# A change to a kernel

A Trainium2 kernel in raw Bass. Each change is traced through the code before it is run; then its result is given, and at the end why.

## The inputs

The reference program's inputs, by name, type and shape:

~~~text
x: float32 [16, 256, 512]
ctx_2048: float32 [16, 256, 512]
L0_attn_qkv_w: float32 [3072, 512]
L0_attn_qkv_b: float32 [3072]
L0_attn_out_w: float32 [512, 2048]
L0_attn_out_b: float32 [512]
L0_attn_sinks: float32 [32]
L0_xattn_ssm_kernel: float32 [32, 512]
L0_xattn_D: float32 [32]
L0_ffn_factors: float32 [8, 512, 512]
L0_ffn_bias: float32 [512]
~~~

## The kernel

This version passes the check below. Parts that the changes do not touch are left out, as marked.

~~~python
import math
from contextlib import ExitStack
import numpy as np
import concourse.bass as bass
from concourse import mybir
F32 = mybir.dt.float32
F32R = mybir.dt.float32r
ALU = mybir.AluOpType
ACT = mybir.ActivationFunctionType
AX = mybir.AxisListType
P = 128
B, T, D = 16, 256, 512
NT = T // P
KD = D // P
HD = 64
NKV, QM = 8, 4
NH = NKV * QM
GS = NKV // 2
GW = (QM + 2) * HD
RW = (QM + 1) * HD
SM_SCALE = 1.0 / math.sqrt(HD)
MASKED = 1.0e30
CHUNK = 2 * (QM + 2) * HD
EPS = 1e-5
SK = P + T
CH, CD = 32, 8
RANK = 8
NPAIR = CD * (CD + 1) // 2
BG = 8
NBG = B // BG
NY = BG * NPAIR
PADW = P + D
def rope_tables():
    theta, scaling, alpha, beta, icl = 150000.0, 32.0, 1.0, 32.0, 256
    half = HD // 2
    freq = theta ** (np.arange(0, HD, 2, dtype=np.float32) / HD)
    conc = 0.1 * math.log(scaling) + 1.0
    low = half * math.log(icl / (beta * 2 * math.pi)) / math.log(theta)
    high = half * math.log(icl / (alpha * 2 * math.pi)) / math.log(theta)
    ramp = np.clip((np.arange(half, dtype=np.float32) - low) / (high - low), 0.0, 1.0)
    mask = 1.0 - ramp
    inv = 1.0 / (scaling * freq) * (1.0 - mask) + 1.0 / freq * mask
    ang = np.outer(np.arange(T, dtype=np.float32), inv)
    cos = (np.cos(ang) * conc).astype(np.float32)
    sin = (np.sin(ang) * conc).astype(np.float32)
    key = np.stack([np.concatenate([cos, cos], axis=1), np.concatenate([-sin, sin], axis=1)], axis=1)
    tab = np.stack([-SM_SCALE * key] * QM + [key], axis=2).astype(np.float32)
    return np.ascontiguousarray(tab.reshape(NT, P, 2 * (QM + 1) * HD).transpose(1, 0, 2))
def score_masks():
    q, k = np.arange(P)[:, None], np.arange(P)[None, :]
    same = np.where(k > q, MASKED, 0.0)
    before = np.where(k <= q, MASKED, 0.0)
    return np.concatenate([same, before, same], axis=1).astype(np.float32)
def wait_apart(eng, passed, *waits):
    for s, v in waits:
        if not isinstance(v, int) or v > 0:
            eng.wait_ge(s, v)
    eng.sem_inc(passed, 1)
def attention_part(nc, x, wqkv, bqkv, wout, bout, sinks, rope, masks, ident, factors, ssm_pad, dcoef,
                   x1_dram, q2_dram, pad_dram, fsum):
    part_dram = nc.dram_tensor("x_part_rows", [B, T, D], F32).ap()
    wq_dram = nc.dram_tensor("w_split", [GS, 2, P, KD * GW], F32).ap()
    wo_dram = nc.dram_tensor("wo_split", [GS, 2, P, 2 * D], F32).ap()
    with ExitStack() as ctx:
        def sb(name, shape, dt=F32):
            return ctx.enter_context(nc.sbuf_tensor(name, shape, dt))
        def ps(name):
            return ctx.enter_context(nc.psum_tensor(name, [P, 512], F32))
        def sem(name):
            return ctx.enter_context(nc.semaphore(name))
        wh = sb("wh", [P, GS, KD, GW], F32R)
        wl = sb("wl", [P, GS, KD, GW], F32R)
        woh = sb("woh", [P, GS, 2, D], F32R)
        wol = sb("wol", [P, GS, 2, D], F32R)
        bias_sb = sb("bias_sb", [P, GS, GW])
        bo_sb = sb("bo_sb", [P, D])
        sink_sb = sb("sink_sb", [P, NH])
        rope_sb = sb("rope_sb", [P, NT, 2, QM + 1, HD])
        mask_sb = sb("mask_sb", [P, SK])
        id_sb = sb("id_sb", [P, P])
        x_in = sb("x_in", [P, NT, D])
        xn = sb("xn", [P, NT, D])
        xTh = sb("xTh", [P, 2, NT, KD, P], F32R)
        xTl = sb("xTl", [P, 2, NT, KD, P], F32R)
        stats = sb("stats", [P, NT, 6])
        mv = sb("mv", [P, NT, 2])
        veps = sb("veps", [P, NT])
        rstd = sb("rstd", [P, NT])
        mhalf = sb("mhalf", [P, NT])
        qk = sb("qk", [P, 2, QM + 1, HD])
        m1 = sb("m1", [P, 2, QM + 1, HD])
        m2 = sb("m2", [P, 2, QM + 1, HD])
        qr = sb("qr", [P, 2, QM + 2, HD])
        vv = sb("vv", [P, NKV, NT, HD])
        qT = sb("qT", [P, 2, 3, T])
        pr = sb("pr", [P, 4, 2, SK])
        mx = sb("mx", [P, 4, 2 * NT])
        sk = sb("sk", [P, 4, 2 * NT])
        es = sb("es", [P, 4, 2 * NT])
        ac = sb("ac", [P, 4, 2 * NT])
        pT = sb("pT", [P, 2, 2, SK])
        den = sb("den", [P, 4, 2 * NT])
        rden = sb("rden", [P, 4, 2 * NT])
        oTh = sb("oTh", [P, 4, NT, 2, P], F32R)
        oTl = sb("oTl", [P, 4, NT, 2, P], F32R)
        xb = sb("xb", [P, NT, D])
        x1 = sb("x1", [P, NT, D])
        work = sb("work", [P, 3 * CHUNK])
        x1n = work[:, 0:NT * D].rearrange("p (t d) -> p t d", t=NT)
        x1T = work[:, NT * D:2 * NT * D].rearrange("p (c t) -> p c t", c=KD)
        st2 = sb("st2", [P, NT, 6])
        mv2 = sb("mv2", [P, NT, 2])
        ve2 = sb("ve2", [P, NT])
        rs2 = sb("rs2", [P, NT])
        tap0 = sb("tap0", [CH, 2])
        wP = ps("wP")
        tP = ps("tP")
        sP = [ps("sP0"), ps("sP1")]
        pP = ps("pP")
        vP = ps("vP")
        oP = [ps("oP0"), ps("oP1")]
        c_in = sem("c_in")
        id_in = sem("id_in")
        mask_landed = sem("mask_landed")
        passed = sem("passed")
        raw_in = [sem(f"raw_in{i}") for i in range(3)]
        hi_done = sem("hi_done")
        lo_done = sem("lo_done")
        spill = sem("spill")
        w_in = [sem(f"w_in{g}") for g in range(GS)]
# ... lines 131 to 146 left out
        qk_ready = sem("qk_ready")
        v_ready = sem("v_ready")
        m_ready = sem("m_ready")
        qr_ready = sem("qr_ready")
        qt_done = sem("qt_done")
        qt_evac = sem("qt_evac")
        s_done = sem("s_done")
        masked = sem("masked")
        sk_ready = sem("sk_ready")
        es_ready = sem("es_ready")
        pt_done = sem("pt_done")
        pt_evac = sem("pt_evac")
        pv_done = sem("pv_done")
        den_ready = sem("den_ready")
        rden_ready = sem("rden_ready")
        pn_ready = sem("pn_ready")
        ot_hi = sem("ot_hi")
        ot_lo = sem("ot_lo")
        out_done = sem("out_done")
        xb_ready = sem("xb_ready")
        x1_ready = sem("x1_ready")
        ln2_chain = sem("ln2_chain")
        ve2_ready = sem("ve2_ready")
        rs2_ready = sem("rs2_ready")
        x1n_ready = sem("x1n_ready")
# ... lines 172 to 174 left out
        x1t_stored = sem("x1t_stored")
        block = ctx.enter_context(nc.Block())
        NCONST = 4
        NM, HM = 2 * B // 2, B // 2
        def chunks(gs):
            return [("qkv", g, i) for g in gs for i in range(2)] + [("out", g, i) for g in gs for i in range(2)]
        first_chunks, second_chunks = chunks(range(GS)), chunks(range(GS, NKV))
        NF = len(first_chunks)
        def raw_of(c):
            kind, g, i = c
            if kind == "qkv":
                return wqkv[:, i * 2:i * 2 + 2, g, :], 2 * GW
            return wout[:, 2 * g + i, :], D
        def placed(c, w, wo):
            kind, g, i = c
            if kind == "qkv":
                return w[:, g % GS, i * 2:i * 2 + 2, :].rearrange("p c n -> p (c n)")
            return wo[:, g % GS, i, :]
        FIRST_PEELED = 4
        def first_of(k):
            return range(min(FIRST_PEELED + 2 * k, NF), min(FIRST_PEELED + 2 * k + 2, NF))
        def second_step(n):
            return divmod((NF - FIRST_PEELED) // 2 + n, 16)
        def second_of(number, k):
            return [n for n in range(len(second_chunks)) if second_step(n) == (number, k)]
        def wait(eng, s, value):
            if isinstance(value, int) and value <= 0:
                return
            eng.wait_ge(s, value)
        class Body:
            def __init__(self, m, sweep, number=None):
                self.m, self.sweep, self.number = m, sweep, number
                self.first = number == 0
                self.drain = number == NM
                self.joint = number == HM
            def here(self, p, lag):
                n = p - lag
                return not (self.first and n < 0) and not (self.drain and n >= 0)
            def old_sweep(self):
                return 0 if self.joint else self.sweep
        def bodies(eng, body):
            body(Body(0, 0, 0))
            body(Body(1, 0, 1))
            with eng.Fori(2, HM - 1) as m:
                body(Body(m, 0))
            body(Body(HM - 1, 0, HM - 1))
            body(Body(HM, 1, HM))
            body(Body(HM + 1, 1, HM + 1))
            with eng.Fori(HM + 2, NM - 1) as m:
                body(Body(m, 1))
            body(Body(NM - 1, 1, NM - 1))
            body(Body(NM, 1, NM))
        def x_next(y, p, j):
            return p % 4 in (1, 2) and j == 0 and not (y.drain or y.number == NM - 1 and p >= 4)
        def rows(a, b):
            return a[b].rearrange("(t p) d -> p t d", p=P)
        @block.sync
        def _(sp):
            sp.dma_start(x_in[:], rows(x, 0)).then_inc(x_landed, 16)
            sp.dma_start(id_sb[:], ident).then_inc(id_in, 16)
            def load_raw(n, c):
                src, width = raw_of(c)
                dst = work[:, (n % 3) * CHUNK:(n % 3) * CHUNK + width]
                if c[0] == "qkv":
                    dst = dst.rearrange("p (c n) -> p c n", c=2)
                sp.dma_start(dst, src).then_inc(raw_in[n % 3], 16)
            for n, c in enumerate(first_chunks):
                if n == 2:
                    sp.dma_start(bias_sb[:].rearrange("p g n -> p (g n)"), bqkv[0:GS * GW].partition_broadcast(P)).then_inc(c_in, 16)
                    sp.dma_start(rope_sb[:].rearrange("p t a m d -> p t (a m d)"), rope).then_inc(c_in, 16)
                if n == 4:
                    sp.dma_start(mask_sb[:], masks).then_inc(mask_landed, 16)
                    sp.dma_start(sink_sb[:], sinks.partition_broadcast(P)).then_inc(c_in, 16)
                    sp.dma_start(bo_sb[:], bout.partition_broadcast(P)).then_inc(c_in, 16)
# ... lines 249 to 258 left out
            def split_loads(n):
                sp.wait_ge(lo_done, NF + n)
                load_raw(3 * (NF + n), second_chunks[n])
            def split_stores(n):
                kind, g, i = second_chunks[n]
                width = raw_of(second_chunks[n])[1]
                dst = (wq_dram if kind == "qkv" else wo_dram)[g - GS]
                sp.wait_ge(hi_done, NF + n + 1)
                sp.wait_ge(lo_done, NF + n + 1)
                for part in range(2):
                    sp.dma_start(dst[part][:, i * width:(i + 1) * width],
                                 work[:, (part + 1) * CHUNK:(part + 1) * CHUNK + width]).then_inc(spill, 16)
            def body(y):
# ... lines 272 to 279 left out
                if y.first:
                    sp.wait_ge(xn_ready, 6)
                    sp.dma_start(x_in[:], rows(x, 3)).then_inc(x_landed, 16)
                    return
                if y.number == 1:
                    sp.wait_ge(tap_added, 1)
# ... lines 286 to 313 left out
        def _(pe):
# ... lines 315 to 341 left out
            def x_transposes(v, j):
                pe.wait_ge(xn_ready, 2 * v + j + 1)
                for c in range(KD):
                    last = pe.transpose(tP[:, c * P:(c + 1) * P], xn[:, j, c * P:(c + 1) * P], id_sb[:])
                last.then_inc(xt_done, 1)
            def qkv(y, p, j):
                h = 16 * y.m + 2 * p + j
                v = 2 * y.m + p // 4
                g = p % GS
                if p % 4 == 0:
                    pe.wait_ge(xt_lo, 2 * v + j + 1)
                if y.first and p < GS:
                    pe.wait_ge(lo_done, 2 * p + 2)
                if y.joint and p < GS:
                    pe.wait_ge(w_in[p], 48)
                wait(pe, qk_ready, h)
                wait(pe, v_ready, h)
                steps = [(xTh, wh), (xTl, wh), (xTh, wl)]
                for c in range(KD):
                    for n, (a, w) in enumerate(steps):
                        last = pe.matmul(wP[:, 0:GW], a[:, p // 4, j, c, :], w[:, g, c, :],
                                         start=(c == 0 and n == 0), stop=(c == KD - 1 and n == 2))
                last.then_inc(qkv_done, 1)
            def q_transposes(y, p, j):
                h = 16 * y.m + 2 * (p - 1) + j
                pe.wait_ge(qr_ready, h + 1)
                tp_free(y, p, j, "middle")
                for c in range(3):
                    last = pe.transpose(tP[:, c * P:(c + 1) * P],
                                        qr[:, j, 2 * c:2 * c + 2, :].rearrange("p a d -> p (a d)"), id_sb[:])
                last.then_inc(qt_done, 1)
            def scores(y, p, j):
                h = 16 * y.m + 2 * (p - 2) + j
                s = p % 2
                pe.wait_ge(qt_evac, h - j + 2)
                wait(pe, masked, h)
                for t in range(NT):
                    for a in range(2):
                        r = slice(a * HD, a * HD + HD)
                        k0 = t * P
                        last = pe.matmul(sP[a][:, k0:P + 2 * k0], qT[r, s, j, t * P:(t + 1) * P],
                                         qT[r, s, 2, 0:(t + 1) * P], start=True, stop=True)
                last.then_inc(s_done, 1)
            def p_transposes(y, p, j, a):
                h = 16 * y.m + 2 * (p - 3) + j
                pe.wait_ge(pn_ready, 2 * h + a + 1)
                wait(pe, pt_evac, 2 * h + a)
                for c in range(3):
                    last = pe.transpose(pP[:, c * P:(c + 1) * P], pr[:, (2 * p + 2 + j) % 4, a, c * P:(c + 1) * P], id_sb[:])
                last.then_inc(pt_done, 1)
            def pv(y, u, j):
                h = 16 * y.m + 2 * u + j
                s = j % 2
                vu = vv[:, u % NKV]
                pe.wait_ge(pt_evac, 2 * h + 2)
                pe.wait_ge(v_ready, h - j + 2)
                wait(pe, ot_lo, h)
                for k in range(NT):
                    for a in range(2):
                        last = pe.matmul(vP[a * HD:(a + 1) * HD, k * P:T], vu[:, k, :],
                                         pT[:, s, a, 2 * k * P:2 * P + k * P], start=(k == 0), stop=(k == 1))
                last.then_inc(pv_done, 1)
            def out_projection(y, p, j):
                u = 8 * y.m + p - 5
                g = (p - 5) % GS
                pe.wait_ge(ot_lo, 2 * u + 2)
                if y.first:
# ... lines 409 to 423 left out
            def x1_transposes(y, p, j):
                pe.wait_ge(x1n_ready, 4 * y.m - 4 + 2 * (p // 4) - 2 * B + j + 1)
                tp_free(y, p, j, "first" if j else "last")
                for c in range(KD):
                    last = pe.transpose(tP[:, c * P:(c + 1) * P], x1n[:, j, c * P:(c + 1) * P], id_sb[:])
                last.then_inc(x1t_done, 1)
            x_transposes(0, 0)
            pe.wait_ge(xt_lo, 1)
            x_transposes(0, 1)
            def body(y):
                for p in range(8):
                    for j in range(2):
                        if y.here(p, 3):
                            p_transposes(y, p, j, 0)
                        if not y.drain:
                            qkv(y, p, j)
                        if p % 4 == 3 and j == 1 and y.old_sweep():
                            x1_transposes(y, p, j)
                        if y.here(p, 3):
                            p_transposes(y, p, j, 1)
                        if y.here(p, 1):
                            q_transposes(y, p, j)
                        if y.here(p, 2):
                            scores(y, p, j)
                        if x_next(y, p, j):
                            tp_free(y, p, j, "last")
                            x_transposes(2 * y.m + p // 4 + 1, p % 4 - 1)
                        if p % 4 == 3 and j == 0 and y.old_sweep():
                            x1_transposes(y, p, j)
                        u, jj = (p - 4, 1) if j == 0 else (p - 3, 0)
                        if y.here(u, 0):
                            pv(y, u, jj)
                        if y.here(p, 5):
                            out_projection(y, p, j)
            bodies(pe, body)
        @block.scalar
        def _(act):
            def split_high(n, src, dst):
                act.copy(dst, src).then_inc(hi_done, 1)
            def second_high(n):
                width = raw_of(second_chunks[n])[1]
                act.wait_ge(raw_in[0], 16 * ((NF + 2) // 3 + n + 1))
                wait(act, spill, 32 * n)
                if n == 0:
                    act.wait_ge(lo_done, NF)
                split_high(n, work[:, 0:width], work[:, CHUNK:CHUNK + width].bitcast(F32R))
            def reload(g):
                act.wait_ge(qkv_done, 16 * (HM - 1) + 2 * (4 + g) + 2)
                act.wait_ge(v_ready, 16 * (HM - 1) + 2 * (4 + g) + 2)
                act.wait_ge(spill, 32 * len(second_chunks))
                act.dma_start(wh[:, g].rearrange("p c n -> p (c n)").bitcast(F32), wq_dram[g, 0]).then_inc(w_in[g], 16)
                act.dma_start(wl[:, g].rearrange("p c n -> p (c n)").bitcast(F32), wq_dram[g, 1]).then_inc(w_in[g], 16)
                act.dma_start(bias_sb[:, g], bqkv[(GS + g) * GW:(GS + g + 1) * GW].partition_broadcast(P)).then_inc(w_in[g], 16)
            def reload_out(g):
                act.wait_ge(out_done, 16 * (HM - 1) + 2 * (4 + g) + 2)
                act.dma_start(woh[:, g].rearrange("p c n -> p (c n)").bitcast(F32), wo_dram[g, 0]).then_inc(wo_in[g], 16)
                act.dma_start(wol[:, g].rearrange("p c n -> p (c n)").bitcast(F32), wo_dram[g, 1]).then_inc(wo_in[g], 16)
            def x_high(v, s, j):
                act.wait_ge(xt_done, 2 * v + j + 1)
                wait(act, qkv_done, 8 * v - 8)
                act.copy(xTh[:, s, j], tP[:, 0:D].rearrange("p (c t) -> p c t", c=KD)).then_inc(xt_hi, 1)
            def q_evac(y, p, j):
                h = 16 * y.m + 2 * (p - 1) + j
                act.wait_ge(qt_done, h + 1)
                wait(act, s_done, h - j - 2)
                act.copy(qT[:, (p - 1) % 2, :, j * P:(j + 1) * P],
                         tP[:, 0:3 * P].rearrange("p (c t) -> p c t", c=3)).then_inc(qt_evac, 1)
            def exps(y, p, j):
                h = 16 * y.m + 2 * (p - 2) + j
                s = (2 * p + j) % 4
                act.wait_ge(masked, h + 1)
                wait(act, den_ready, h - 3)
                for a in range(2):
                    for t in range(NT):
                        cols = slice(t * P, P + 2 * t * P)
                        i = 2 * a + t
                        act.activation(pr[:, s, a, cols], pr[:, s, a, cols], ACT.Exp, bias=mx[:, s, i:i + 1],
                                       scale=-1.0, accum_out=ac[:, s, i:i + 1])
                act.wait_ge(sk_ready, h + 1)
                act.activation(es[:, s, :], sk[:, s, :], ACT.Exp).then_inc(es_ready, 1)
            def p_evac(y, p, j, a):
                h = 16 * y.m + 2 * (p - 3) + j
                act.wait_ge(pt_done, 2 * h + a + 1)
                if a == 0:
                    wait(act, pv_done, h - 1)
                act.copy(pT[:, j, a, :], pP[:, 0:SK]).then_inc(pt_evac, 1)
            def o_high(y, u, j):
                h = 16 * y.m + 2 * u + j
                act.wait_ge(pv_done, h + 1)
                wait(act, out_done, h - j - 6)
                act.copy(oTh[:, u % 4, :, j, :], vP[:, 0:T].rearrange("p (t n) -> p t n", t=NT)).then_inc(ot_hi, 1)
            def x1_evac(y, p, j):
                n = 4 * y.m - 4 + 2 * (p // 4) - 2 * B + j
                act.wait_ge(x1t_done, n + 1)
                wait(act, x1t_stored, 8 * (n - j))
                act.copy(x1T[:, :, j * P:(j + 1) * P], tP[:, 0:D].rearrange("p (c t) -> p c t", c=KD)).then_inc(x1t_evac, 1)
            def first_high(n):
                width = raw_of(first_chunks[n])[1]
                act.wait_ge(raw_in[n % 3], 16 * (n // 3 + 1))
                split_high(n, work[:, (n % 3) * CHUNK:(n % 3) * CHUNK + width], placed(first_chunks[n], wh, woh))
            for n in range(FIRST_PEELED):
                first_high(n)
                if n < NT:
                    x_high(0, 0, n)
            def body(y):
                for p in range(8):
                    for j in range(2):
                        if y.here(p, 3):
                            p_evac(y, p, j, 0)
                        if p % 4 == 3 and j == 1 and y.old_sweep():
                            x1_evac(y, p, j)
                        if y.here(p, 3):
                            p_evac(y, p, j, 1)
                        if y.here(p, 1):
                            q_evac(y, p, j)
                        if x_next(y, p, j):
                            x_high(2 * y.m + p // 4 + 1, (p // 4 + 1) % 2, p % 4 - 1)
                        if p % 4 == 3 and j == 0 and y.old_sweep():
                            x1_evac(y, p, j)
                        u, jj = (p - 4, 1) if j == 0 else (p - 3, 0)
                        if y.here(u, 0):
                            o_high(y, u, jj)
                        if y.here(p, 2):
                            exps(y, p, j)
                        if y.first:
# ... lines 549 to 560 left out
        def _(pool):
            pool.memset(mhalf[:], -0.5).then_inc(mhalf_set, 1)
            pool.wait_ge(mhalf_set, 1)
            def power(src, dst, ready, done, n):
                pool.wait_ge(ready, n)
                pool.tensor_tensor(dst[:], src[:], mhalf[:], ALU.pow).then_inc(done, 1)
            def cos_sin_parts(y, p, j):
                h = 16 * y.m + 2 * p + j
                pool.wait_ge(qk_ready, h + 1)
                wait(pool, qr_ready, h - 1)
                pool.tensor_tensor(m1[:, j], qk[:, j], rope_sb[:, j, 0], ALU.mult)
                half = HD // 2
                for s in range(2):
                    d, o = s * half, (1 - s) * half
                    last = pool.tensor_tensor(m2[:, j, :, d:d + half], qk[:, j, :, o:o + half],
                                              rope_sb[:, j, 1, :, d:d + half], ALU.mult)
                last.then_inc(m_ready, 1)
            def sinks_shifted(y, p, j):
                h = 16 * y.m + 2 * (p - 2) + j
                s = (2 * p + j) % 4
                sweep = 0 if y.joint and p < 2 else y.sweep
                head = QM * (GS * sweep + (p - 2) % GS) + 2 * j
                pool.wait_ge(masked, h + 1)
                pool.tensor_tensor(sk[:, s, :].rearrange("p (a t) -> p a t", a=2), mx[:, s, :].rearrange("p (a t) -> p a t", a=2),
                                   sink_sb[:, head:head + 2].unsqueeze(2).broadcast_to([P, 2, NT]), ALU.add).then_inc(sk_ready, 1)
            power(veps, rstd, ve_ready, rstd_ready, 1)
            pool.wait_ge(c_in, 16 * NCONST)
            def body(y):
                for p in range(8):
                    for j in range(2):
# ... lines 591 to 594 left out
                        if p % 4 == 1 and j == 0 and y.old_sweep():
                            power(ve2, rs2, ve2_ready, rs2_ready, 2 * y.m - 1 + p // 4 - B)
                        if y.here(p, 2):
                            sinks_shifted(y, p, j)
                    a = p // 4
                    if p % 4 == 3 and not y.old_sweep() and not (y.first and a == 0) and not (y.joint and a == 1):
                        pool.wait_ge(xb_landed, 16 * (2 * y.m + a))
                        for t in range(NT):
                            last = pool.tensor_tensor(xb[:, t, :], xb[:, t, :], bo_sb[:], ALU.add)
                        last.then_inc(xb_ready, 1)
                    if y.first:
                        if p > 0:
                            pool.wait_ge(f_in, 16 * p)
                            pool.dma_start(fsum[:], factors[p], accum_op=ALU.add, max_dma_last_dim=4 * D).then_inc(f_in, 16)
                        else:
                            pool.dma_start(fsum[:], factors[0]).then_inc(f_in, 16)
                    if y.first and p == 7:
                        pool.wait_ge(tap_in, 48)
                        pool.tensor_tensor(tap0[:, 0:1], tap0[:, 0:1], tap0[:, 1:2], ALU.add).then_inc(tap_added, 1)
            bodies(pool, body)
            pool.wait_ge(f_in, 16 * RANK)
        @block.vector
        def _(dve):
            def layernorm_start(src, st, mvv, ve, chain, n, ready):
                for t in range(NT):
                    last = dve.bn_stats(st[:, t, :], src[:, t, :])
                last.then_inc(chain, 1)
                wait_apart(dve, passed, (chain, n + 1))
                for t in range(NT):
                    last = dve.bn_aggr(mvv[:, t, :], st[:, t, :])
                last.then_inc(chain, 1)
                dve.wait_ge(chain, n + 2)
                dve.tensor_scalar(ve[:], mvv[:, :, 1], EPS, None, ALU.add).then_inc(ready, 1)
            def layernorm_end(dst, src, mvv, rs, done):
                for t in range(NT):
                    dve.tensor_scalar(dst[:, t, :], src[:, t, :], mvv[:, t, 0:1], rs[:, t:t + 1],
                                      ALU.subtract, ALU.mult).then_inc(done, 1)
            def ln1_start(v):
                dve.wait_ge(x_landed, 16 * v + 16)
                layernorm_start(x_in, stats, mv, veps, ln_chain, 2 * v, ve_ready)
            def ln1_end(v):
                dve.wait_ge(rstd_ready, v + 1)
                wait(dve, xt_done, 2 * v)
                layernorm_end(xn, x_in, mv, rstd, xn_ready)
            def x_low(v, s, j):
                dve.wait_ge(xt_hi, 2 * v + j + 1)
                wait(dve, qkv_done, 8 * v - 8)
                dve.tensor_tensor(xTl[:, s, j].rearrange("p c t -> p (c t)"), tP[:, 0:D],
                                  xTh[:, s, j].rearrange("p c t -> p (c t)").bitcast(F32), ALU.subtract).then_inc(xt_lo, 1)
            def o_low(y, u, j):
                h = 16 * y.m + 2 * u + j
                dve.wait_ge(ot_hi, h + 1)
                dve.tensor_tensor(oTl[:, u % 4, :, j, :], vP[:, 0:T].rearrange("p (t n) -> p t n", t=NT),
                                  oTh[:, u % 4, :, j, :].bitcast(F32), ALU.subtract).then_inc(ot_lo, 1)
            def qkv_evac(y, p, j):
                h = 16 * y.m + 2 * p + j
                g = p % GS
                dve.wait_ge(qkv_done, h + 1)
                wait(dve, m_ready, h - 1)
                if y.joint and p < GS:
                    dve.wait_ge(w_in[g], 48)
                dve.tensor_tensor(qk[:, j].rearrange("p a d -> p (a d)"), wP[:, 0:RW], bias_sb[:, g, 0:RW],
                                  ALU.add).then_inc(qk_ready, 1)
                wait(dve, pv_done, h - j - 14)
                dve.tensor_tensor(vv[:, p, j, 0:HD], wP[:, RW:GW], bias_sb[:, g, RW:GW], ALU.add).then_inc(v_ready, 1)
            def rotate(y, u, j):
                h = 16 * y.m + 2 * u + j
                dve.wait_ge(m_ready, h + 1)
                wait(dve, qt_done, h - 1)
                dve.tensor_tensor(qr[:, j, 0:QM], m1[:, j, 0:QM], m2[:, j, 0:QM], ALU.add)
                dve.tensor_tensor(qr[:, j, QM:QM + 2], m1[:, j, QM:QM + 1].broadcast_to([P, 2, HD]),
                                  m2[:, j, QM:QM + 1].broadcast_to([P, 2, HD]), ALU.add).then_inc(qr_ready, 1)
            def mask_min(y, p, j):
                h = 16 * y.m + 2 * (p - 2) + j
                s = (2 * p + j) % 4
                wait_apart(dve, passed, (mask_landed, 16), (s_done, h + 1), (pt_done, 2 * (h - 3)), (es_ready, h - 3))
                for a in range(2):
                    for t in range(NT):
                        cols = slice(t * P, P + 2 * t * P)
                        last = dve.tensor_tensor_reduce(pr[:, s, a, cols], sP[a][:, cols], mask_sb[:, cols], 1.0, 3.0e38,
                                                        ALU.add, ALU.min, mx[:, s, 2 * a + t:2 * a + t + 1])
                last.then_inc(masked, 1)
            def divide(y, u, j):
                h = 16 * y.m + 2 * u + j
                s = (2 * u + j) % 4
                dve.wait_ge(es_ready, h + 1)
                dve.tensor_tensor(den[:, s], ac[:, s], es[:, s], ALU.add).then_inc(den_ready, 1)
                dve.wait_ge(den_ready, h + 1)
                dve.reciprocal(rden[:, s], den[:, s]).then_inc(rden_ready, 1)
                dve.wait_ge(rden_ready, h + 1)
                for a in range(2):
                    for t in range(NT):
                        cols = slice(t * P, P + 2 * t * P)
                        i = 2 * a + t
                        last = dve.tensor_scalar(pr[:, s, a, cols], pr[:, s, a, cols], rden[:, s, i:i + 1], None, ALU.mult)
                    last.then_inc(pn_ready, 1)
            def residual(y, a, t):
                v = 2 * y.m - 2 + a
                late = y.old_sweep()
                if late:
                    dve.wait_ge(xb_landed, 16 * v + 16)
                else:
                    dve.wait_ge(xb_ready, v + 1)
                dve.wait_ge(out_done, 8 * v + 7 + t)
                wait(dve, x1_stored, 16 * v)
                dve.tensor_tensor(x1[:, t, :], oP[t][:], xb[:, t, :], ALU.add).then_inc(x1_ready, 1)
                if late and t == NT - 1:
                    dve.wait_ge(x1_ready, 2 * v + 2)
                    layernorm_start(x1, st2, mv2, ve2, ln2_chain, 2 * (v - B), ve2_ready)
            def ln2_end(y, a):
                v = 2 * y.m - 2 + a - B
                dve.wait_ge(rs2_ready, v + 1)
                wait(dve, x1t_done, 2 * v)
                layernorm_end(x1n, x1, mv2, rs2, x1n_ready)
# ... lines 709 to 711 left out
            def first_low(n):
                c = first_chunks[n]
                width = raw_of(c)[1]
                dve.wait_ge(hi_done, n + 1)
                dve.tensor_tensor(placed(c, wl, wol), work[:, (n % 3) * CHUNK:(n % 3) * CHUNK + width],
                                  placed(c, wh, woh).bitcast(F32), ALU.subtract).then_inc(lo_done, 1)
# ... lines 718 to 721 left out
            dve.wait_ge(c_in, 16 * NCONST)
            def second_low(n):
                width = raw_of(second_chunks[n])[1]
                dve.wait_ge(hi_done, NF + n + 1)
                dve.tensor_tensor(work[:, 2 * CHUNK:2 * CHUNK + width].bitcast(F32R), work[:, 0:width],
                                  work[:, CHUNK:CHUNK + width], ALU.subtract).then_inc(lo_done, 1)
            def body(y):
                for p in range(8):
                    for j in range(2):
                        u, jj = (p - 1, 1) if j == 0 else (p, 0)
                        if y.here(u, 0):
                            rotate(y, u, jj)
                        u, jj = (p - 3, 1) if j == 0 else (p - 2, 0)
                        if y.here(u, 0):
                            divide(y, u, jj)
                        if not y.drain:
                            qkv_evac(y, p, j)
                        if y.here(p, 2):
                            mask_min(y, p, j)
                        if x_next(y, p, j):
                            x_low(2 * y.m + p // 4 + 1, (p // 4 + 1) % 2, p % 4 - 1)
                        u, jj = (p - 4, 1) if j == 0 else (p - 3, 0)
                        if y.here(u, 0):
                            o_low(y, u, jj)
                        if p % 4 == 0 and not (y.drain or y.number == NM - 1 and p == 4):
                            if j == 0:
                                ln1_start(2 * y.m + p // 4 + 1)
                            else:
# ... lines 750 to 761 left out
def conv_part(nc, ctx_in, pad_dram, q2_dram, big):
    with ExitStack() as ctx:
        def sb(name, shape):
            return ctx.enter_context(nc.sbuf_tensor(name, shape, F32))
        def sem(name):
            return ctx.enter_context(nc.semaphore(name))
# ... lines 768 to 773 left out
        y = ctx.enter_context(nc.psum_tensor("y", [P, 2, KD, 512], F32))
# ... lines 775 to 786 left out
        res_placed = sem("res_placed")
        block = ctx.enter_context(nc.Block())
        def units(eng, body):
            for bg in range(NBG):
                base = bg * CH
                if bg == 0:
                    body(0, 0, bg, 0)
                    body(1, 1, bg, 1)
                with eng.Fori(1 if bg == 0 else 0, CH // 2) as i:
                    for s in range(2):
                        body(base + 2 * i + s, 2 * i + s, bg, s)
        def wait(eng, s, value):
            if isinstance(value, int) and value <= 0:
                return
            eng.wait_ge(s, value)
        @block.sync
        def _(sp):
            def body(u, h, bg, s):
                wait(sp, kv_ready, u - 1)
                sp.dma_start(kk[:, s], ctx_in[bg, h]).then_inc(kk_landed[s], 16)
                wait(sp, conv_done, u - 1)
                sp.dma_start(tap[:, s], bass.AP(tensor=pad_dram.tensor, offset=h * PADW, ap=[[1, P], [1, D]]))\
                  .then_inc(tap_landed[s], 16)
                if isinstance(u, int) and u == 0:
                    for b in range(BG):
                        sp.dma_start(big[:, b], q2_dram[b]).then_inc(q_landed[0], 16)
            units(sp, body)
        @block.gpsimd
        def _(pool):
            def body(u, h, bg, s):
                pool.wait_ge(kk_landed[s], 8 * (u - s) + 16)
                wait(pool, conv_done, u - 1)
                n = 8 * BG
                k0 = kk[:, s, :, 0:8, :].rearrange("p c i b -> p c (i b)")
                row = k0.ap[1][0]
                shifted = bass.AP(tensor=k0.tensor, offset=k0.offset, ap=[list(k0.ap[0]), [row, KD], [BG, 4], [1, n]])
                pool.tensor_tensor(kv[:, s, :, 0:4 * n].rearrange("p c (d n) -> p c d n", d=4),
                                   k0.unsqueeze(2).broadcast_to([P, KD, 4, n]), shifted, ALU.mult)
                pool.tensor_tensor(kv[:, s, :, 4 * n:NY],
                                   kk[:, s, :, 0:4, :].rearrange("p c i b -> p c (i b)"),
                                   kk[:, s, :, 4:8, :].rearrange("p c i b -> p c (i b)"), ALU.mult).then_inc(kv_ready, 1)
            units(pool, body)
        @block.scalar
        def _(act):
            def fetch(u, h, bg, s):
                wait_apart(act, conv_passed, (q_landed[bg], 16 * BG), (terms_ready, u - 1))
                mine = big[:, bg * BG:(bg + 1) * BG, :, :]
                act.copy(qs[:, s, :, 0:8, :], mine[:, :, :, bass.ds(h * CD, 8)].rearrange("p b c i -> p c i b"))
                act.copy(qs[:, s, :, 8:12, :], mine[:, :, :, bass.ds(h * CD, 4)].rearrange("p b c i -> p c i b")).then_inc(qs_ready, 1)
            def place(u, h, bg, s):
                wait_apart(act, conv_passed, (q_landed[bg], 16 * BG), (res_ready, u + 1))
                act.copy(big[:, bg * BG:(bg + 1) * BG, :, bass.ds(h * CD, CD)].rearrange("p b c i -> p c i b"),
                         res[:, s].rearrange("p c (i b) -> p c i b", i=CD)).then_inc(res_placed, 1)
            for bg in range(NBG):
# ... lines 841 to 857 left out
        def _(pe):
            def body(u, h, bg, s):
                pe.wait_ge(tap_landed[s], 8 * (u - s) + 16)
                pe.wait_ge(kv_ready, u + 1)
                wait(pe, res_ready, u - 1)
                for d in range(KD):
                    for c in range(d, KD):
                        last = pe.matmul(y[:, s, c, 0:NY], tap[:, s, d * P:(d + 1) * P], kv[:, s, c - d, :],
                                         start=(d == 0), stop=(d == c))
                last.then_inc(conv_done, 1)
            units(pe, body)
        @block.vector
        def _(dve):
            n = CD * BG
            def body(u, h, bg, s):
# ... lines 873 to 880 left out
                def at(first, *dims):
                    return bass.AP(tensor=tt.tensor, offset=tt.offset + first, ap=[list(part), row, *dims])
# ... lines 883 to 889 left out
                dve.tensor_tensor(y[:, s, :, NY:NY + 3 * n].rearrange("p c (d n) -> p c d n", d=3),
                                  yy[:, :, n:4 * n].rearrange("p c (d n) -> p c d n", d=3),
                                  shifted, ALU.mult).then_inc(terms_ready, 1)
                dve.wait_ge(terms_ready, u + 1)
                dve.tensor_tensor(y[:, s, :, 0:3 * n], tt[:, :, 0:3 * n], y[:, s, :, NY:NY + 3 * n],
                                  ALU.add).then_inc(three_added, 1)
                dve.wait_ge(three_added, u + 1)
                dve.tensor_tensor(tt[:, :, 0:2 * n], tt[:, :, 3 * n:5 * n], y[:, s, :, 0:2 * n],
                                  ALU.add).then_inc(two_added, 1)
                dve.wait_ge(two_added, u + 1)
                dve.tensor_tensor(y[:, s, :, 3 * n:4 * n], tt[:, :, 0:n], y[:, s, :, 2 * n:3 * n],
                                  ALU.add).then_inc(one_added, 1)
                dve.wait_ge(one_added, u + 1)
                wait(dve, res_placed, u - 1)
                dve.tensor_tensor(res[:, s], tt[:, :, n:2 * n], y[:, s, :, 3 * n:4 * n], ALU.add).then_inc(res_ready, 1)
            units(dve, body)
def mix_part(nc, x1_dram, big, bias, ident, fsum, out):
    NV = B * NT
    with ExitStack() as ctx:
        def sb(name, shape, dt=F32):
            return ctx.enter_context(nc.sbuf_tensor(name, shape, dt))
        def sem(name):
            return ctx.enter_context(nc.semaphore(name))
        def ps(name):
            return [ctx.enter_context(nc.psum_tensor(f"{name}{t}", [P, 512], F32)) for t in range(NT)]
# ... lines 915 to 957 left out
        def wait(eng, s, value):
            if isinstance(value, int) and value <= 0:
                return
            eng.wait_ge(s, value)
        def steps(eng, body, lag=3):
            for v in range(4):
                body(v, v)
            with eng.Fori(1, NV // 4) as i:
                for w in range(4):
                    body(4 * i + w, w)
            for v in range(NV, NV + lag):
                body(v, v % 4)
        def has(v, lag):
            return not isinstance(v, int) or 0 <= v - lag < NV
# ... lines 972 to 974 left out
            def load(v, b, m):
                wait(sp, a_done, v - 2)
                sp.dma_start(stage[:, m], big[:, b]).then_inc(staged[m], 16)
                wait(sp, x2_ready, v - 2)
                sp.dma_start(xr[:, m], x1_dram[b].rearrange("(t p) d -> p t d", p=P)).then_inc(xr_landed[m], 16)
# ... lines 980 to 986 left out
        def _(act):
            def evac(v, t):
                act.wait_ge(n_done, v + 1)
                wait(act, f_done, v - 1)
                act.copy(nTh[:, t], nP[t][:].rearrange("p (c n) -> p c n", c=KD)).then_inc(n_hi, 1)
            def normalise(v, t):
                act.wait_ge(shift3_ready, v + 1)
                wait(act, n_done, v - 1)
                act.activation(xn3[:, t], x2[:, t], ACT.Identity, bias=shift3[:, t:t + 1],
                               scale=rs3[:, t:t + 1]).then_inc(xn3_ready, 1)
            for c in range(KD):
                act.copy(fh[:, c], fsum[:, c]).then_inc(f_hi, 1)
            def store(v, t, row):
                act.wait_ge(fin_ready, v + 1)
                act.dma_start(row, fin[:, t]).then_inc(stored[t], 16)
            rows = out.rearrange("b (t p) d -> (b t) p d", p=P)
            def body(v, w):
                t = w % 2
                if has(v, 2):
                    evac(v - 2, t)
                if has(v, 0):
                    normalise(v, t)
                if has(v, 4):
                    store(v - 4, t, rows[v - 4])
# ... lines 1011 to 1014 left out
        def _(pool):
# ... lines 1016 to 1018 left out
            def body(v, w):
                t = w % 2
                if has(v, 0):
                    pool.wait_ge(ve3_ready, v + 1)
                    pool.tensor_tensor(rs3[:, t:t + 1], ve3[:, t:t + 1], mhalf3[:, t:t + 1], ALU.pow).then_inc(rs3_ready, 1)
                    pool.wait_ge(rs3_ready, v + 1)
                    pool.tensor_tensor(shift3[:, t:t + 1], nmean3[:, t:t + 1], rs3[:, t:t + 1], ALU.mult).then_inc(shift3_ready, 1)
                    wait(pool, fin_ready, v - 3)
                    pool.tensor_tensor(x2b[:, w], x2[:, t], bias3[:], ALU.add).then_inc(x2b_ready, 1)
            steps(pool, body, lag=0)
        @block.tensor
# ... lines 1030 to 1056 left out
        def _(dve):
            def body(v, w):
                t, m = w % 2, w // 2
                if has(v, 0):
# ... lines 1061 to 1063 left out
                    wait(dve, xn3_ready, v - 1)
                    dve.tensor_tensor(x2[:, t], aP[t][:], xr[:, m, t], ALU.add).then_inc(x2_ready, 1)
                    dve.wait_ge(x2_ready, v + 1)
                    dve.bn_stats(st3[:, t], x2[:, t]).then_inc(chain3, 1)
# ... lines 1068 to 1070 left out
                    dve.tensor_scalar(nmean3[:, t:t + 1], mv3[:, t, 0:1], -1.0, None, ALU.mult)
                    dve.tensor_scalar(ve3[:, t:t + 1], mv3[:, t, 1:2], EPS, None, ALU.add).then_inc(ve3_ready, 1)
                if has(v, 4):
                    dve.wait_ge(f_done, v - 3)
                    dve.wait_ge(x2b_ready, v - 3)
                    wait(dve, stored[t], 8 * (v - 4 - t))
                    dve.scalar_tensor_tensor(fin[:, t], fP[t][:], 1.0 / math.sqrt(RANK), x2b[:, w],
                                             ALU.mult, ALU.add).then_inc(fin_ready, 1)
                if has(v, 2):
                    dve.wait_ge(n_hi, v - 1)
# ... lines 1081 to 1087 left out
def decoder_layer(nc, x, ctxt, wqkv, bqkv, wout, bout, sinks, ssm_pad, dcoef, factors, bias, rope, masks, ident, out):
    x1_dram = nc.dram_tensor("x1_rows", [B, T, D], F32).ap()
    q2_dram = nc.dram_tensor("q2_cols", [B, P, KD, T], F32).ap()
    pad_dram = nc.dram_tensor("padded_taps", [CH, PADW], F32).ap()
    with nc.sbuf_tensor("fsum", [P, KD, D], F32) as fsum:
        attention_part(nc, x, wqkv, bqkv, wout, bout, sinks, rope, masks, ident, factors, ssm_pad, dcoef,
                       x1_dram, q2_dram, pad_dram, fsum)
        with nc.sbuf_tensor("big", [P, B, KD, T], F32) as big:
            conv_part(nc, ctxt, pad_dram, q2_dram, big)
            mix_part(nc, x1_dram, big, bias, ident, fsum, out)
# ... lines 1098 to 1123 left out
def kernel(**inputs):
    import concourse.bacc as bacc
    from concourse.bass_utils import run_bass_kernel_spmd
    nc = bacc.Bacc("TRN2", target_bir_lowering=False, num_devices=1)
    arrays = layout(inputs)
    args = {name: nc.dram_tensor(f"in_{name}", a.shape, mybir.dt.from_np(a.dtype), kind="ExternalInput").ap()
            for name, a in arrays.items()}
    out = nc.dram_tensor("out_rows", [B, T, D], F32, kind="ExternalOutput").ap()
    decoder_layer(nc, out=out, **args)
    r = run_bass_kernel_spmd(nc, [{f"in_{name}": a for name, a in arrays.items()}], core_ids=[0])
    return r.results[0]["out_rows"]
~~~

## The check

Each version is built for the chip and then run in the instruction-level simulator with its race detector on. The run must end, and the outputs must be finite and agree with the reference within bounds. A version can fail by a data race, a semaphore race, a deadlock, NaN or inf, wrong values, a read of memory that it has not written, or a refusal by the build. The simulator fills memory that was never written with NaN and refuses most reads of bytes that still belong to an earlier tile.

## Change 1, to the kernel above

~~~diff
--- before.py
+++ after.py
@@ -4,6 +4,7 @@
 import concourse.bass as bass
 from concourse import mybir
 F32 = mybir.dt.float32
+I32 = mybir.dt.int32
 F32R = mybir.dt.float32r
 ALU = mybir.AluOpType
 ACT = mybir.ActivationFunctionType
@@ -48,9 +49,8 @@
     return np.ascontiguousarray(tab.reshape(NT, P, 2 * (QM + 1) * HD).transpose(1, 0, 2))
 def score_masks():
     q, k = np.arange(P)[:, None], np.arange(P)[None, :]
-    same = np.where(k > q, MASKED, 0.0)
-    before = np.where(k <= q, MASKED, 0.0)
-    return np.concatenate([same, before, same], axis=1).astype(np.float32)
+    later = np.where(k > q, MASKED, 0.0)
+    return np.concatenate([later, np.zeros((P, P)), q > k, q <= k], axis=1).astype(np.float32)
 def wait_apart(eng, passed, *waits):
     for s, v in waits:
         if not isinstance(v, int) or v > 0:
@@ -76,7 +76,7 @@
         bo_sb = sb("bo_sb", [P, D])
         sink_sb = sb("sink_sb", [P, NH])
         rope_sb = sb("rope_sb", [P, NT, 2, QM + 1, HD])
-        mask_sb = sb("mask_sb", [P, SK])
+        mask_sb = sb("mask_sb", [P, 4 * P])
         id_sb = sb("id_sb", [P, P])
         x_in = sb("x_in", [P, NT, D])
         xn = sb("xn", [P, NT, D])
@@ -93,7 +93,7 @@
         qr = sb("qr", [P, 2, QM + 2, HD])
         vv = sb("vv", [P, NKV, NT, HD])
         qT = sb("qT", [P, 2, 3, T])
-        pr = sb("pr", [P, 4, 2, SK])
+        pr = sb("pr", [P, 4, 2, T])
         mx = sb("mx", [P, 4, 2 * NT])
         sk = sb("sk", [P, 4, 2 * NT])
         es = sb("es", [P, 4, 2 * NT])
@@ -115,7 +115,7 @@
         tap0 = sb("tap0", [CH, 2])
         wP = ps("wP")
         tP = ps("tP")
-        sP = [ps("sP0"), ps("sP1")]
+        sP = ctx.enter_context(nc.psum_tensor("sP", [P, 2, 512], F32))
         pP = ps("pP")
         vP = ps("vP")
         oP = [ps("oP0"), ps("oP1")]
@@ -156,6 +156,8 @@
         es_ready = sem("es_ready")
         pt_done = sem("pt_done")
         pt_evac = sem("pt_evac")
+        pt_masked = sem("pt_masked")
+        merged = sem("merged")
         pv_done = sem("pv_done")
         den_ready = sem("den_ready")
         rden_ready = sem("rden_ready")
@@ -379,21 +381,23 @@
                     for a in range(2):
                         r = slice(a * HD, a * HD + HD)
                         k0 = t * P
-                        last = pe.matmul(sP[a][:, k0:P + 2 * k0], qT[r, s, j, t * P:(t + 1) * P],
+                        last = pe.matmul(sP[:, a, k0:P + 2 * k0], qT[r, s, j, t * P:(t + 1) * P],
                                          qT[r, s, 2, 0:(t + 1) * P], start=True, stop=True)
                 last.then_inc(s_done, 1)
-            def p_transposes(y, p, j, a):
+            def p_transposes(y, p, j):
                 h = 16 * y.m + 2 * (p - 3) + j
-                pe.wait_ge(pn_ready, 2 * h + a + 1)
-                wait(pe, pt_evac, 2 * h + a)
-                for c in range(3):
-                    last = pe.transpose(pP[:, c * P:(c + 1) * P], pr[:, (2 * p + 2 + j) % 4, a, c * P:(c + 1) * P], id_sb[:])
+                pe.wait_ge(pn_ready, h + 1)
+                wait(pe, pt_masked, h)
+                for a in range(2):
+                    for t in range(NT):
+                        last = pe.transpose(pP[:, (2 * a + t) * P:(2 * a + t + 1) * P],
+                                            pr[:, (2 * p + 2 + j) % 4, a, t * P:(t + 1) * P], id_sb[:])
                 last.then_inc(pt_done, 1)
             def pv(y, u, j):
                 h = 16 * y.m + 2 * u + j
                 s = j % 2
                 vu = vv[:, u % NKV]
-                pe.wait_ge(pt_evac, 2 * h + 2)
+                pe.wait_ge(pt_masked, h + 1)
                 pe.wait_ge(v_ready, h - j + 2)
                 wait(pe, ot_lo, h)
                 for k in range(NT):
@@ -434,13 +438,11 @@
                 for p in range(8):
                     for j in range(2):
                         if y.here(p, 3):
-                            p_transposes(y, p, j, 0)
+                            p_transposes(y, p, j)
                         if not y.drain:
                             qkv(y, p, j)
                         if p % 4 == 3 and j == 1 and y.old_sweep():
                             x1_transposes(y, p, j)
-                        if y.here(p, 3):
-                            p_transposes(y, p, j, 1)
                         if y.here(p, 1):
                             q_transposes(y, p, j)
                         if y.here(p, 2):
@@ -495,18 +497,17 @@
                 wait(act, den_ready, h - 3)
                 for a in range(2):
                     for t in range(NT):
-                        cols = slice(t * P, P + 2 * t * P)
+                        cols = slice(t * P, (t + 1) * P)
                         i = 2 * a + t
                         act.activation(pr[:, s, a, cols], pr[:, s, a, cols], ACT.Exp, bias=mx[:, s, i:i + 1],
                                        scale=-1.0, accum_out=ac[:, s, i:i + 1])
                 act.wait_ge(sk_ready, h + 1)
                 act.activation(es[:, s, :], sk[:, s, :], ACT.Exp).then_inc(es_ready, 1)
-            def p_evac(y, p, j, a):
+            def p_evac(y, p, j):
                 h = 16 * y.m + 2 * (p - 3) + j
-                act.wait_ge(pt_done, 2 * h + a + 1)
-                if a == 0:
-                    wait(act, pv_done, h - 1)
-                act.copy(pT[:, j, a, :], pP[:, 0:SK]).then_inc(pt_evac, 1)
+                act.wait_ge(pt_done, h + 1)
+                wait(act, pv_done, h - 1)
+                act.copy(pT[:, j, :, 0:P], pP[:].rearrange("p (a k) -> p a k", a=2)[:, :, 0:P]).then_inc(pt_evac, 1)
             def o_high(y, u, j):
                 h = 16 * y.m + 2 * u + j
                 act.wait_ge(pv_done, h + 1)
@@ -529,11 +530,9 @@
                 for p in range(8):
                     for j in range(2):
                         if y.here(p, 3):
-                            p_evac(y, p, j, 0)
+                            p_evac(y, p, j)
                         if p % 4 == 3 and j == 1 and y.old_sweep():
                             x1_evac(y, p, j)
-                        if y.here(p, 3):
-                            p_evac(y, p, j, 1)
                         if y.here(p, 1):
                             q_evac(y, p, j)
                         if x_next(y, p, j):
@@ -667,12 +666,16 @@
             def mask_min(y, p, j):
                 h = 16 * y.m + 2 * (p - 2) + j
                 s = (2 * p + j) % 4
-                wait_apart(dve, passed, (mask_landed, 16), (s_done, h + 1), (pt_done, 2 * (h - 3)), (es_ready, h - 3))
-                for a in range(2):
-                    for t in range(NT):
-                        cols = slice(t * P, P + 2 * t * P)
-                        last = dve.tensor_tensor_reduce(pr[:, s, a, cols], sP[a][:, cols], mask_sb[:, cols], 1.0, 3.0e38,
-                                                        ALU.add, ALU.min, mx[:, s, 2 * a + t:2 * a + t + 1])
+                wait_apart(dve, passed, (mask_landed, 16), (s_done, h + 1), (pt_done, h - 3), (es_ready, h - 3))
+                dve.copy_predicated(sP[:, :, 2 * P:3 * P], mask_sb[:, 0:P].bitcast(I32).unsqueeze(1).broadcast_to([P, 2, P]),
+                                    sP[:, :, P:2 * P]).then_inc(merged, 1)
+                for t in range(NT):
+                    if t:
+                        wait_apart(dve, passed, (merged, h + 1))
+                    for a in range(2):
+                        last = dve.tensor_tensor_reduce(pr[:, s, a, t * P:(t + 1) * P], sP[:, a, 2 * t * P:(2 * t + 1) * P],
+                                                        mask_sb[:, t * P:(t + 1) * P], 1.0, 3.0e38, ALU.add, ALU.min,
+                                                        mx[:, s, 2 * a + t:2 * a + t + 1])
                 last.then_inc(masked, 1)
             def divide(y, u, j):
                 h = 16 * y.m + 2 * u + j
@@ -684,10 +687,19 @@
                 dve.wait_ge(rden_ready, h + 1)
                 for a in range(2):
                     for t in range(NT):
-                        cols = slice(t * P, P + 2 * t * P)
+                        cols = slice(t * P, (t + 1) * P)
                         i = 2 * a + t
                         last = dve.tensor_scalar(pr[:, s, a, cols], pr[:, s, a, cols], rden[:, s, i:i + 1], None, ALU.mult)
-                    last.then_inc(pn_ready, 1)
+                last.then_inc(pn_ready, 1)
+            def mask_transposed(y, p, j):
+                h = 16 * y.m + 2 * (p - 3) + j
+                dve.wait_ge(pt_evac, h + 1)
+                wait(dve, pv_done, h - 1)
+                src = pP[:].rearrange("p (a k) -> p a k", a=2)[:, :, P:2 * P]
+                dve.tensor_tensor(pT[:, j, :, P:SK].rearrange("p a (u q) -> p a u q", u=2),
+                                  src.unsqueeze(2).broadcast_to([P, 2, 2, P]),
+                                  mask_sb[:, 2 * P:4 * P].rearrange("p (u q) -> p u q", u=2).unsqueeze(1).broadcast_to([P, 2, 2, P]),
+                                  ALU.mult).then_inc(pt_masked, 1)
             def residual(y, a, t):
                 v = 2 * y.m - 2 + a
                 late = y.old_sweep()
@@ -734,6 +746,8 @@
                         u, jj = (p - 3, 1) if j == 0 else (p - 2, 0)
                         if y.here(u, 0):
                             divide(y, u, jj)
+                        if y.here(p, 3):
+                            mask_transposed(y, p, j)
                         if not y.drain:
                             qkv_evac(y, p, j)
                         if y.here(p, 2):
~~~

### Trace

1. The hunks, in order.
 - `I32` is added.
 - `score_masks` now returns four P-wide blocks: later, zeros, `q > k`, `q <= k`.
 - `mask_sb` grows to 4P columns and `pr` shrinks to T per head.
 - `sP` becomes one [P,2,512] PSUM tensor.
 - Semaphores `pt_masked` and `merged` are added.
 - `scores` indexes `sP[:, a, ...]`.
 - `p_transposes` does both heads, four blocks, one `pt_done` per h; `pv` waits on `pt_masked`.
 - The PE body drops the second transpose call.
 - `exps` uses P-wide slices.
 - `p_evac` copies only columns 0:P of both heads; the ACT body drops the second call.
 - `mask_min` gains `copy_predicated`.
 - `divide` increments `pn_ready` once.
 - `mask_transposed` is new and is called between `divide` and `qkv_evac`.

2. Space. `pr` goes from 4·2·384·4 = 12288 bytes to 8192; `mask_sb` goes from 1536 to 2048. SBUF shrinks by 3584 bytes. PSUM: wP 1, tP 1, sP 2, pP 1, vP 1, oP 2, which is 8 banks, all of them. Each `sP[:, a]` is 2048 bytes, so each score matmul stays inside one bank.

3. Is the merge the right arithmetic? `scores` for t=1 writes columns 128:384: 128:256 is query tile 1 against key tile 0, 256:384 against key tile 1. The old masks kept k>q of the former and k<=q of the latter, which are complementary. `copy_predicated` overwrites 256:384 with 128:256 where the mask block 0:P is nonzero, that is k>q. The bits of 1e30 are nonzero as int32 and 0.0 is all zeros. For t=1 the reduction reads `2 * t * P` = 256:384 with mask block 128:256, zeros. For t=0 it reads 0:128 with the later block. The same keys per row survive, so minimum and exp sum are unchanged.

4. Operand legality of `copy_predicated`. The data tensor is in PSUM, the mask in SBUF, the output fp32 in PSUM. The Trainium skill's PSUM page allows a VectorE instruction one tensor input from PSUM; the second would read as zeros. Mask and data are the two inputs, and only one is in PSUM. Does keeping the old output count as an input? Where the predicate is false nothing need be written, so the destination is not a named input. The Trainium skill does not say more. The Vector page's start-partition check on `CopyPredicated` concerns SBUF inputs; only the mask is one. Both banks lie in one access pattern, as in the conv part's `y[:, s, :, ...]`, where output and input also share a bank.

5. Same-engine order in `mask_min`. According to the skill's Vector page, the DVE's own DRAIN does not make a same-engine read after write safe, and a semaphore is one thing that removes the stale read. The t=0 pair reads 0:128, untouched by the merge, and needs none. Before t=1, `wait_apart(dve, passed, (merged, h + 1))` stands. `merged` rises once per h: h=0 waits 1, h=1 waits 2, and at m=5, p=2, j=0, h=80 waits 81. The count fits. Nothing printed waits on `passed`, so its extra increments are harmless.

6. Reuse of sP and pr. `scores` waits `masked` >= h, and `masked` sits on the last reduction, which comes after the `merged` wait, so the merge is covered. `pr` slot h%4 was last read by the transposes of h-4; `pt_done` now counts one per h, and the wait h-3 means h-4 is done. `pn_ready` rises once per h after both heads, and PE waits h+1. All counts agree.

7. Transposed layout. `pP` column block 2a+t holds pr block t of head a: a=1, t=1 ends at 512, the full bank. ACT's view "(a k)" with k=256 takes 0:128, the t=0 block, into `pT[:, j, :, 0:P]`. DVE takes 128:256, the merged block with key on partitions and query on columns. Mask u=0 is row>column, key>query, the key-tile-0 part, into pT 128:256. Mask u=1 is row<=column, into 256:384. `pv` reads `2 * k * P:2 * P + k * P`: k=0 gives 0:256, k=1 gives 256:384. Each half gets its own keys, and every pT byte read is written first.

8. The operands of `mask_transposed` have free dims [2,2,128], three, with step-0 broadcasts; GpSimd and DVE in the conv part use three free dims in `tensor_tensor` too, and the skill's operand encoding keeps partitions apart from the element steps. One input is in PSUM, one in SBUF; output is SBUF fp32. `mask_sb` had landed: the first call, h=0, comes after the same queue's `mask_landed` wait in `mask_min`.

9. Bank conflicts on pP. ACT reads after `pt_done` h+1; DVE reads after `pt_evac` h+1; PE rewrites for h after `pt_masked` >= h. Three engines take turns. Could `pv` see ACT's part unfinished, since it no longer waits on `pt_evac`? DVE's multiply follows the `pt_evac` wait and carries the `pt_masked` increment, so the order is transitive. pT slot j reuse: both ACT and DVE wait `pv_done` >= h-1, so `pv` of h-2 is finished.

10. Could the new DVE wait deadlock? At p=3, j=0, h=0: DVE waits `pt_evac` 1; ACT's `p_evac` opens its step and waits `pt_done` 1; PE's `p_transposes` opens its step and waits `pn_ready` 1. `divide` of h=0 ran on DVE at p=2, j=1. At p=3, j=1, h=1: `divide` of h=1 ran at p=3, j=0. PE also waits `pt_masked` 1, from DVE at p=3, j=0. Each step depends on earlier steps. `pv(u=p-3, 0)` at j=1 needs `mask_transposed` of p, j=0; `pv(p-4, 1)` at j=0 needs that of p-1, j=1. Both are earlier on DVE.

11. The trailing ACT work before the next `p_evac`, and the drain. `reload(g)` needs `v_ready` of p=4+g, j=1; its call site and the tail of DVE's body are left out, so its place is not judged. `first_high` needs loads for which DVE's earlier `first_low` suffices by the printed peel numbers, though the load waits are unseen. In the drain `here(p, 3)` holds for p = 0..2 on all three engines, so the last h = 511 gets one increment of each kind.

12. `x1_transposes` at p%4==3, j==1 used to stand between the two head transposes. Now both precede it, and `x1_evac` follows `p_evac` on ACT: the same order on both queues. `tp_free` is left out; its calls keep their relative order among tP users.

13. Weighing. No fault was found in counts, layout, bank turns or step order. The riskiest new access is the merge into `sP`, read again by the t=1 reduction; `wait_apart(dve, passed, (merged, h + 1))` closes it. What remains is the builder's view of `copy_predicated` on PSUM and the unseen ACT lines. The forecast is that the version passes.

Verdict before the run: it passes the check (chance of passing: 82 in 100).

### Result

The version passed the check. It also gave the right result on a Trainium2 chip.

## Why change 1 passed

A near version failed with a data race:

~~~text
PsumBankConflict: PSUM bank conflict (core 0): DVE READ(pP) and the earlier Activation READ(pP) both use PSUM bank 4, partitions 0-31, and nothing orders them: the earlier instruction is Activation instruction #35 and engine DVE is only synchronized with Activation instructions through #34.
Prior Instruction I-7237 : ACT TensorCopy wait:S[pt_done]>=1 out=[dt.float32@pT_set:[[1536, 128], [384, 2], [1, 128]]] in=[dt.float32@pP_set:[[512, 128], [256, 2], [1, 128]]]  update:S[pt_evac]++1
[cut]
~~~

From that version to this one:

~~~diff
--- before.py
+++ after.py
@@ -388,5 +388,4 @@
                 h = 16 * y.m + 2 * (p - 3) + j
                 pe.wait_ge(pn_ready, h + 1)
-                wait(pe, pt_evac, h)
                 wait(pe, pt_masked, h)
                 for a in range(2):
@@ -399,5 +398,4 @@
                 s = j % 2
                 vu = vv[:, u % NKV]
-                pe.wait_ge(pt_evac, h + 1)
                 pe.wait_ge(pt_masked, h + 1)
                 pe.wait_ge(v_ready, h - j + 2)
@@ -696,5 +694,5 @@
             def mask_transposed(y, p, j):
                 h = 16 * y.m + 2 * (p - 3) + j
-                dve.wait_ge(pt_done, h + 1)
+                dve.wait_ge(pt_evac, h + 1)
                 wait(dve, pv_done, h - 1)
                 src = pP[:].rearrange("p (a k) -> p a k", a=2)[:, :, P:2 * P]
@@ -746,9 +744,9 @@
                         if y.here(u, 0):
                             rotate(y, u, jj)
-                        if y.here(p, 3):
-                            mask_transposed(y, p, j)
                         u, jj = (p - 3, 1) if j == 0 else (p - 2, 0)
                         if y.here(u, 0):
                             divide(y, u, jj)
+                        if y.here(p, 3):
+                            mask_transposed(y, p, j)
                         if not y.drain:
                             qkv_evac(y, p, j)
~~~

`pP` is one PSUM bank, and it now has two reading engines: ACT copies columns 0:P of each head, DVE multiplies P:2 * P. The columns are disjoint, but the Trainium skill's PSUM page says any two engines on one bank and quadrant collide, read against read included. So the two reads have to be ordered, and here DVE comes after ACT.

`dve.wait_ge(pt_evac, h + 1)` does that, because `pt_evac` is incremented by ACT's copy itself. PE rewrites the bank only after `wait(pe, pt_masked, h)`, and `pt_masked` follows DVE's read.

The near version had `dve.wait_ge(pt_done, h + 1)`, the same condition that releases ACT. The message names exactly that pair: DVE READ(pP) against ACT instruction I-7237, which waits `pt_done` >= 1 and updates `pt_evac`, on bank 4. Since DVE now orders itself behind ACT, PE's two `pt_evac` waits became redundant and were dropped. The later call place, after `divide`, is not shown by any run to matter for this fault.

In the kernel before the change only ACT read `pP`, between PE's `pt_done` and `pt_evac`, so no second reader existed. The merge into `sP` is the other risk; `wait_apart(dve, passed, (merged, h + 1))` orders it.

The trace in hindsight. The forecast was right, and step 9 decided it: ACT reads after `pt_done`, DVE after `pt_evac`, PE rewrites after `pt_masked`. Step 13 ranks the `sP` merge as riskiest, while the near version broke at the `pP` turn.

One step is false. Step 11 says "the last h = 511"; with `NM = 2 * B // 2` = 16, p = 2 and j = 1, h = 16·16 + 2·(2 - 3) + 1 = 255. The one-increment-per-h finding stands.

Step 4 left open how the builder sees `copy_predicated` on PSUM; the pass and the chip run settle it for this operand form. Steps 11 and 12 rest partly on left-out lines (ACT's `reload` call sites, DVE's tail, `tp_free`); the run ended, so no deadlock lay there.

To carry over. When a change splits the reading of one PSUM bank and quadrant between two engines, check that the second reader is ordered after the first reader's instruction, for example by a wait on a semaphore which that instruction increments; the producer's increment that releases both is not enough, even if their columns are disjoint.
